# A change to a kernel

A Trainium2 kernel in raw Bass. Each change is traced through the code before it is run; then its result is given, and at the end why.

## The inputs

The reference program's inputs, by name, type and shape:

~~~text
x: float32 [128, 64, 256]
adj: int32 [128, 64, 64]
L0_gnn_W_proj: float32 [256, 256]
L0_gnn_W_att: float32 [8, 64]
L0_gnn_b_att: float32 [8]
L1_gnn_attn_w: float32 [3, 512]
L1_gnn_attn_b: float32 [3]
L1_gnn_W1: float32 [3, 256, 1024]
L1_gnn_b1: float32 [3, 1024]
L1_gnn_W2: float32 [3, 1024, 256]
L1_gnn_b2: float32 [3, 256]
L1_gnn_g1: float32 [3, 256]
L1_gnn_beta1: float32 [3, 256]
L1_gnn_g2: float32 [3, 256]
L1_gnn_beta2: float32 [3, 256]
~~~

## The kernel

This version passes the check below. Parts that the changes do not touch are left out, as marked.

~~~python
from contextlib import ExitStack
import concourse.bass as bass
from concourse import mybir
F32 = mybir.dt.float32
F32R = mybir.dt.float32r
I32 = mybir.dt.int32
ALU = mybir.AluOpType
ACT = mybir.ActivationFunctionType
AX = mybir.AxisListType.X
P = 128
NEG = -1e30
SLOPE = 0.2
EPS = 1e-5
def at_least(eng, sem, value):
    if not isinstance(value, int) or value > 0:
        eng.wait_ge(sem, value)
def pause(eng, sem, value, own):
    if not isinstance(value, int) or value > 0:
        eng.wait_ge(sem, value)
        eng.sem_inc(own, 1)
class Steps:
    def __init__(self, eng, sem, per):
        self.eng, self.sem, self.per, self.base, self.k = eng, sem, per, 0, 0
    def unit(self, n):
        assert self.k in (0, self.per), self.k
        self.base, self.k = n * self.per, 0
    def done(self, instruction):
        self.k += 1
        instruction.then_inc(self.sem, 1)
    def wait(self):
        self.eng.wait_ge(self.sem, self.base + self.k)
def graph_net(nc, x, adj, w_proj, w_att, b_att, attn_w, attn_b, w1, b1, w2, b2, g1, beta1, g2, beta2, out):
    B, N, D = x.shape
    H, K2 = w_att.shape
    HK = K2 // 2
    L, _, F = w1.shape
    NT = B * N // P
    GPT = P // N
    KD = D // P
    CF = F // P
    TG = 4
    NG = NT // TG
    TOK = TG * P
    QG = 4
    LAPS = NG // QG
    SLOTS = L * QG
    WC = D + 2 * H
    HC = HK + 1
    RING = 2
# ... lines 50 to 52 left out
    res_d = nc.dram_tensor("first_block_out", (P, NT, D), F32, kind="Internal").ap()
    act_d = nc.dram_tensor("second_block_in", (P, NT, D), F32, kind="Internal").ap()
    def row(ap, n):
        return ap.rearrange("(a n) -> a n", a=1).broadcast_to([P, n])
    ctx = ExitStack()
    with ctx:
        def sb(name, shape, dt=F32, where=None):
            return (where or ctx).enter_context(nc.sbuf_tensor(name, shape, dt))
        def sem(name):
            return ctx.enter_context(nc.semaphore(name))
        bank = [ctx.enter_context(nc.psum_tensor(f"bank{i}", [P, 512], F32)) for i in range(8)]
        ident = sb("ident", [P, P])
        node_of = sb("node_of", [P, N])
        same_graph = sb("same_graph", [P, P])
        minus_half = sb("minus_half", [P, TG])
# ... lines 68 to 77 left out
        with setup:
# ... lines 79 to 91 left out
            JOBS = [(l, which) for l in range(L) for which in (1, 2)]
            blk = setup.enter_context(nc.Block())
            @blk.sync
            def _(sp):
                with nc.allow_non_contiguous_dma(reason="small columns"):
                    for k in range(KD):
                        sp.dma_start(wcat[:, k, 0:D], w_proj[k * P:(k + 1) * P, :]).then_inc(s_cat, 16)
                    for i in range(2):
                        sp.dma_start(watt_row[:, i], w_att[:, i * HK:(i + 1) * HK].rearrange("(a h) k -> a h k", a=1)
                                     .broadcast_to([P, H, HK])).then_inc(s_cat, 16)
                    sp.dma_start(b1_raw[:], b1.rearrange("l (c p) -> p l c", p=P)).then_inc(s_col, 16)
                    sp.dma_start(g1_col[:], g1.rearrange("l (c p) -> p l c", p=P)).then_inc(s_col, 16)
                    sp.dma_start(beta1_col[:], beta1.rearrange("l (c p) -> p l c", p=P)).then_inc(s_col, 16)
                    for n, (l, which) in enumerate(JOBS):
                        if n >= 2:
                            sp.wait_ge(s_lo, n - 1 + 1)
                        if which == 1:
                            sp.dma_start(stage[:, n % 2, :].rearrange("p (c f) -> p c f", c=KD),
                                         w1[l].rearrange("(c p) f -> p c f", p=P)).then_inc(s_w[n % 2], 16)
                        else:
                            sp.dma_start(stage[:, n % 2, :].rearrange("p (c d) -> p c d", c=CF),
                                         w2[l].rearrange("(c p) d -> p c d", p=P)).then_inc(s_w[n % 2], 16)
            @blk.gpsimd
            def _(pool):
                pool.memset(ident[:], 0.0).then_inc(s_fill, 1)
                pool.memset(node_of[:], 0.0).then_inc(s_fill, 1)
                pool.memset(minus_half[:], -0.5).then_inc(s_const, 1)
                pool.wait_ge(s_fill, 2)
                pool.affine_select(out=ident[:], in_=ident[:], compare_op=ALU.not_equal, fill=1.0, base=0,
                                   pattern=[[-1, P]], channel_multiplier=1).then_inc(s_const, 1)
                pool.affine_select(out=node_of[:], in_=node_of[:], compare_op=ALU.not_equal, fill=1.0, base=0,
                                   pattern=[[-1, N]], channel_multiplier=1).then_inc(s_fill, 1)
                pool.wait_ge(s_fill, 3)
                pool.affine_select(out=node_of[:], in_=node_of[:], compare_op=ALU.not_equal, fill=1.0, base=-N,
                                   pattern=[[-1, N]], channel_multiplier=1).then_inc(s_const, 1)
                with nc.allow_non_contiguous_dma(reason="broadcast rows"):
                    for l in range(L):
                        for dst, src in ((g1_row, g1), (c1_row, beta1), (g2_row, g2), (beta2_row, beta2), (b2_row, b2)):
                            pool.dma_start(dst[:, l, :], row(src[l], D)).then_inc(s_rows, 16)
                        pool.dma_start(att_row[:, l].rearrange("p a d -> p (a d)"), row(attn_w[l], 2 * D)).then_inc(s_rows, 16)
                    pool.dma_start(attb_row[:], row(attn_b, L)).then_inc(s_rows, 16)
                    pool.dma_start(batt_row[:], row(b_att, H)).then_inc(s_rows, 16)
                pool.wait_ge(s_rows, 16 * (6 * L + 2))
                pool.tensor_tensor(c1_row[:], c1_row[:], b2_row[:], ALU.add).then_inc(s_const, 1)
            @blk.tensor
            def _(pe):
                pe.wait_ge(s_col, 48)
                for l in range(L):
                    n = 2 * l
                    pe.wait_ge(s_w[0], 16 * (l + 1))
                    for c in range(CF):
                        for k in range(KD):
                            mm = pe.matmul(bank[0][:, l * CF + c:l * CF + c + 1],
                                           stage[:, n % 2, k * F + c * P:k * F + (c + 1) * P], beta1_col[:, l, k:k + 1],
                                           start=(k == 0), stop=(k == KD - 1))
                    mm.then_inc(s_bias, 1)
            @blk.scalar
            def _(act):
                act.wait_ge(s_su, 2 * KD * 2)
                act.copy(wcat_hi[:], wcat[:]).then_inc(s_hi, 1)
                for n, (l, which) in enumerate(JOBS):
                    if which == 1:
                        act.wait_ge(s_scaled, (l + 1) * KD)
                        act.copy(w1_hi[:, l].rearrange("p c f -> p (c f)"), stage[:, n % 2, :]).then_inc(s_hi, 1)
                    else:
                        act.wait_ge(s_w[1], 16 * (l + 1))
                        act.copy(w2_hi[:, l].rearrange("p c f -> p (c f)"), stage[:, n % 2, :]).then_inc(s_hi, 1)
            @blk.vector
            def _(dve):
                dve.memset(same_graph[:], 0.0).then_inc(s_same, 1)
                dve.wait_ge(s_same, 1)
                for g in range(GPT):
                    dve.memset(same_graph[g * N:(g + 1) * N, g * N:(g + 1) * N], 1.0).then_inc(s_same, 1)
                dve.wait_ge(s_cat, 16 * (KD + 2))
                done = 0
                for k in range(KD):
                    for i in range(2):
                        if done:
                            dve.wait_ge(s_su, done)
                        dve.tensor_tensor(prod[:], wcat[:, k, 0:D].rearrange("p (h k) -> p h k", h=H), watt_row[:, i],
                                          ALU.mult).then_inc(s_su, 1)
                        dve.wait_ge(s_su, done + 1)
                        dve.tensor_reduce(wcat[:, k, D + i * H:D + (i + 1) * H], prod[:], AX, ALU.add).then_inc(s_su, 1)
                        done += 2
                dve.wait_ge(s_hi, 1)
                dve.tensor_tensor(wcat_lo[:], wcat[:], wcat_hi[:].bitcast(F32), ALU.subtract).then_inc(s_lo, 1)
                dve.wait_ge(s_col, 48)
                for n, (l, which) in enumerate(JOBS):
                    if which == 1:
                        dve.wait_ge(s_bias, l + 1)
                        dve.tensor_tensor(b1_col[:, l], bank[0][:, l * CF:(l + 1) * CF], b1_raw[:, l], ALU.add).then_inc(s_b1, 1)
                        for k in range(KD):
                            w = stage[:, n % 2, k * F:(k + 1) * F]
                            dve.tensor_scalar(w, w, g1_col[:, l, k:k + 1], None, ALU.mult).then_inc(s_scaled, 1)
                        dve.wait_ge(s_scaled, (l + 1) * KD)
                        hi, lo = w1_hi, w1_lo
                    else:
                        hi, lo = w2_hi, w2_lo
                    dve.wait_ge(s_hi, n + 2)
                    dve.tensor_tensor(lo[:, l].rearrange("p c f -> p (c f)"), stage[:, n % 2, :],
                                      hi[:, l].rearrange("p c f -> p (c f)").bitcast(F32), ALU.subtract).then_inc(s_lo, 1)
                dve.wait_ge(s_lo, len(JOBS) + 1)
        first = ExitStack()
        with first:
            XR = 16
            xin = sb("xin", [P, XR, D], where=first)
            adjin = sb("adjin", [P, XR, N], I32, where=first)
            hrelu = sb("hrelu", [P, 2, D], where=first)
            hT_hi, hT_lo = (sb(n, [P, 2, D], F32R, where=first) for n in ("hT_hi", "hT_lo"))
            xh = sb("xh", [P, 4, H, HC], where=first)
            a_src = sb("a_src", [P, 2, H], where=first)
            a_dst = sb("a_dst", [P, 2, H], where=first)
            dst_diag = sb("dst_diag", [P, H, N], where=first)
            no_edge = sb("no_edge", [P, N], where=first)
            masked, scored, leaky, shifted = (sb(n, [P, H, N], where=first) for n in ("masked", "scored", "leaky", "shifted"))
            top, top_s, top_l = (sb(n, [P, H], where=first) for n in ("top", "top_s", "top_l"))
# ... lines 208 to 211 left out
            x_res = sb("x_res", [P, 8, D], where=first)
            x_act = sb("x_act", [P, 8, D], where=first)
            stats = sb("stats", [P, 2, 6], where=first)
            mv = sb("mv", [P, 4, 2], where=first)
            rstd = sb("rstd", [P, 4, 1], where=first)
            nmr = sb("nmr", [P, 4, 1], where=first)
            mv2, rstd2, nmr2 = (sb(n, [P, 4, k], where=first) for n, k in (("mv2", 2), ("rstd2", 1), ("nmr2", 1)))
            vare, vare2 = (sb(n, [P, 4, 1], where=first) for n in ("vare", "vare2"))
# ... lines 220 to 229 left out
            HEAD, LAG = 12, 7
            def steps(eng, step):
                for tau in range(HEAD):
                    step(tau, tau)
                with eng.Fori(HEAD // 4, NT // 4) as i:
                    for t in range(4):
                        step(i * 4 + t, t)
                for tau in range(NT, NT + LAG):
                    step(tau, tau)
            def has(T):
                return not isinstance(T, int) or 0 <= T < NT
            @blk.sync
            def _(sp):
                def load_group(g, part):
                    pause(sp, q_ld, 32 * g, q_own_sp)
                    sp.dma_start(xin[:, part * 4:part * 4 + 4, :], x_v[:, bass.ts(g, 4), :]).then_inc(q_ld, 16)
                    sp.dma_start(adjin[:, part * 4:part * 4 + 4, :], adj_v[:, bass.ts(g, 4), :]).then_inc(q_ld, 16)
                def store_group(g, half):
                    pause(sp, q_res, 4 * g + 4, q_own_sp)
                    pause(sp, q_act, 4 * g + 4, q_own_sp)
                    pause(sp, q_st, 32 * g, q_own_sp)
                    sp.dma_start(res_d[:, bass.ts(g, 4), :], x_res[:, half * 4:half * 4 + 4, :]).then_inc(q_st, 16)
                    sp.dma_start(act_d[:, bass.ts(g, 4), :], x_act[:, half * 4:half * 4 + 4, :]).then_inc(q_st, 16)
                for g in range(4):
                    load_group(g, g)
                with sp.Fori(0, NG // 4 - 1) as i:
                    for part in range(4):
                        store_group(i * 4 + part, part % 2)
                        load_group(i * 4 + (part + 4), part)
                for g in range(NG - 4, NG):
                    store_group(g, g % 2)
                sp.wait_ge(q_st, 32 * NG)
            @blk.tensor
            def _(pe):
                def step(tau, t):
                    T, r = tau - 6, (t - 6)
                    if has(T):
                        pe.wait_ge(q_ev, 2 * T + 2)
                        pe.wait_ge(q_xh, T + 1)
                        at_least(pe, q_res, T)
                        for h in range(H):
                            mm = pe.matmul(bank[7][:, h * HC:(h + 1) * HC], weights_T[:, r % 2, h, :],
                                           xh[:, r % 4, h, :], start=True, stop=True)
                        mm.then_inc(q_ag, 1)
                    T, r = tau - 5, (t - 5)
                    if has(T):
                        pe.wait_ge(q_e, 2 * T + 2)
                        at_least(pe, q_ev, 2 * T)
                        for h in range(H):
                            mm = pe.transpose(bank[5 + h // 4][:, (h % 4) * P:(h % 4 + 1) * P], weights[:, h, :], ident[:])
                        mm.then_inc(q_wt, 1)
                    T, r = tau - 4, (t - 4)
                    if has(T):
                        pe.wait_ge(q_diag, T + 1)
                        at_least(pe, q_msk, T)
                        pe.matmul(bank[4][:], same_graph[:], dst_diag[:].rearrange("p h j -> p (h j)"),
                                  start=True, stop=True).then_inc(q_bc, 1)
                    T, r = tau - 3, (t - 3)
                    if has(T):
                        pe.wait_ge(q_lo, T + 1)
                        at_least(pe, q_xh, T - 1)
                        at_least(pe, q_asd, 2 * (T - 1))
                        for k in range(KD):
                            for p, (a, w) in enumerate(((hT_hi, wcat_hi), (hT_hi, wcat_lo), (hT_lo, wcat_hi))):
                                mm = pe.matmul(bank[2 + r % 2][:, 0:WC], a[:, r % 2, k * P:(k + 1) * P], w[:, k, :],
                                               start=(k == 0 and p == 0), stop=(k == KD - 1 and p == 2))
                        mm.then_inc(q_xp, 1)
                    T, r = tau - 2, (t - 2)
                    if has(T):
                        pe.wait_ge(q_h, T + 1)
                        at_least(pe, q_lo, T - 1)
                        for k in range(KD):
                            mm = pe.transpose(bank[r % 2][:, k * P:(k + 1) * P], hrelu[:, r % 2, k * P:(k + 1) * P], ident[:])
                        mm.then_inc(q_tr, 1)
                steps(pe, step)
            @blk.scalar
            def _(act):
                def step(tau, t):
                    T, r = tau - 7, (t - 7)
                    if has(T):
                        act.wait_ge(q_nmr2, T + 1)
                        if r % 4 == 0:
                            at_least(act, q_st, 8 * (T - 4))
                        act.activation(x_act[:, T % 8, :],
                                       x_res[:, T % 8, :], ACT.Relu,
                                       bias=nmr2[:, r % 4, :], scale=rstd2[:, r % 4, :]).then_inc(q_act, 1)
                    T, r = tau - 5, (t - 5)
                    if has(T):
                        act.wait_ge(q_wt, T + 1)
                        at_least(act, q_ag, T - 1)
                        for b in range(2):
                            act.copy(weights_T[:, r % 2, 4 * b:4 * b + 4, :].rearrange("p h i -> p (h i)"),
                                     bank[5 + b][:]).then_inc(q_ev, 1)
                    T, r = tau - 4, (t - 4)
                    if has(T):
                        act.wait_ge(q_d, T + 1)
                        at_least(act, q_wt, T)
                        if isinstance(T, int) and T == 0:
                            act.wait_ge(q_zero, 1)
                        for g in range(GPT):
                            act.activation(weights[g * N:(g + 1) * N, :, g * N:(g + 1) * N],
                                           shifted[g * N:(g + 1) * N], ACT.Exp).then_inc(q_e, 1)
                    T, r = tau - 3, (t - 3)
                    if has(T):
                        act.wait_ge(q_xp, T + 1)
                        at_least(act, q_ag, T - 3)
                        if isinstance(T, int) and T == 0:
                            act.wait_ge(q_zero, 2)
                        act.copy(xh[:, r % 4, :, 0:HK], bank[2 + r % 2][:, 0:D].rearrange("p (h k) -> p h k", h=H)).then_inc(q_xh, 1)
                    T, r = tau - 2, (t - 2)
                    if has(T):
                        act.wait_ge(q_tr, T + 1)
                        at_least(act, q_xp, T - 1)
                        act.copy(hT_hi[:, r % 2, :], bank[r % 2][:, 0:D]).then_inc(q_hi, 1)
                    T, r = tau - 1, (t - 1)
                    if has(T):
                        act.wait_ge(q_nmr, T + 1)
                        at_least(act, q_tr, T - 1)
                        act.activation(hrelu[:, r % 2, :], xin[:, T % XR, :], ACT.Relu,
                                       bias=nmr[:, r % 4, :], scale=rstd[:, r % 4, :]).then_inc(q_h, 1)
                steps(act, step)
            @blk.gpsimd
            def _(pool):
                def step(tau, t):
                    T, r = tau - 6, (t - 6)
                    if has(T):
                        pool.wait_ge(q_mv2, 2 * T + 2)
                        pool.tensor_tensor(rstd2[:, r % 4, :], vare2[:, r % 4, :], minus_half[:, 0:1], ALU.pow).then_inc(q_rs2, 1)
                    T, r = tau - 4, (t - 4)
                    if has(T):
                        pool.wait_ge(q_msk, T + 1)
                        at_least(pool, q_d, T)
                        pool.tensor_tensor(scored[:], masked[:], a_src[:, r % 2, :].unsqueeze(2).broadcast_to([P, H, N]),
                                           ALU.add).then_inc(q_sc, 1)
                    T, r = tau - 3, (t - 3)
                    if has(T):
                        pool.wait_ge(q_asd, 2 * T + 2)
                        at_least(pool, q_bc, T)
                        pool.tensor_tensor(dst_diag[:], node_of[:].unsqueeze(1).broadcast_to([P, H, N]),
                                           a_dst[:, r % 2, :].unsqueeze(2).broadcast_to([P, H, N]), ALU.mult).then_inc(q_diag, 1)
                    T, r = tau, t
                    if has(T):
                        pool.wait_ge(q_mv, 2 * T + 2)
                        pool.tensor_tensor(rstd[:, r % 4, :], vare[:, r % 4, :], minus_half[:, 0:1], ALU.pow).then_inc(q_rs, 1)
                steps(pool, step)
            @blk.vector
            def _(dve):
                dve.memset(weights[:], 0.0).then_inc(q_zero, 1)
                dve.memset(xh[:, :, :, HK:HC], 1.0).then_inc(q_zero, 1)
                score = Steps(dve, q_vs, 5)
                heads = Steps(dve, q_vh, 3)
                def step(tau, t):
                    T, r = tau - 7, (t - 7)
                    if has(T):
                        dve.wait_ge(q_rs2, T + 1)
                        dve.scalar_tensor_tensor(nmr2[:, r % 4, :], mv2[:, r % 4, 0:1], -1.0, rstd2[:, r % 4, :],
                                                 ALU.mult, ALU.mult).then_inc(q_nmr2, 1)
                    T, r = tau - 6, (t - 6)
                    if has(T):
                        heads.unit(T)
                        dve.wait_ge(q_ag, T + 1)
                        G = bank[7][:, 0:H * HC].rearrange("p (h k) -> p h k", h=H)
                        heads.done(dve.reciprocal(inv[:].unsqueeze(2), G[:, :, HK:HC]))
                        heads.wait()
                        heads.done(dve.scalar_tensor_tensor(headout[:].rearrange("p (h k) -> p h k", h=H), G[:, :, 0:HK],
                                                            0.0, inv[:].unsqueeze(2).broadcast_to([P, H, HK]),
                                                            ALU.max, ALU.mult))
                        heads.wait()
                        if r % 4 == 0:
                            at_least(dve, q_st, 8 * (T - 4))
                        xr = x_res[:, T % 8, :]
                        dve.tensor_tensor(xr, headout[:], xin[:, T % XR, :], ALU.add).then_inc(q_res, 1)
                        pause(dve, q_res, T + 1, q_own)
                        heads.done(dve.bn_stats(stats[:, 1, :], xr))
                        heads.wait()
                        dve.sem_inc(q_own, 1)
                        dve.bn_aggr(mv2[:, r % 4, :], stats[:, 1, :]).then_inc(q_mv2, 1)
                        dve.wait_ge(q_mv2, 2 * T + 1)
                        dve.tensor_scalar(vare2[:, r % 4, :], mv2[:, r % 4, 1:2], EPS, None, ALU.add).then_inc(q_mv2, 1)
                    T, r = tau - 4, (t - 4)
                    if has(T):
                        score.unit(T)
                        score.done(dve.tensor_scalar(no_edge[:], adjin[:, T % XR, :], 0.0, NEG, ALU.is_le, ALU.mult))
                        score.wait()
                        dve.wait_ge(q_bc, T + 1)
                        at_least(dve, q_sc, T)
                        dve.tensor_tensor(masked[:], bank[4][:].rearrange("p (h j) -> p h j", h=H),
                                          no_edge[:].unsqueeze(1).broadcast_to([P, H, N]), ALU.add).then_inc(q_msk, 1)
                        dve.wait_ge(q_msk, T + 1)
                        score.done(dve.tensor_reduce(top[:], masked[:], AX, ALU.max))
                        score.wait()
                        score.done(dve.tensor_tensor(top_s[:], top[:], a_src[:, r % 2, :], ALU.add))
                        score.wait()
                        score.done(dve.scalar_tensor_tensor(top_l[:], top_s[:], SLOPE, top_s[:], ALU.mult, ALU.max))
                        dve.wait_ge(q_sc, T + 1)
                        score.done(dve.scalar_tensor_tensor(leaky[:], scored[:], SLOPE, scored[:], ALU.mult, ALU.max))
                        score.wait()
                        at_least(dve, q_e, 2 * T)
                        dve.tensor_tensor(shifted[:], leaky[:], top_l[:].unsqueeze(2).broadcast_to([P, H, N]),
                                          ALU.subtract).then_inc(q_d, 1)
                    T, r = tau - 3, (t - 3)
                    if has(T):
                        dve.wait_ge(q_xh, T + 1)
                        at_least(dve, q_sc, T - 1)
                        at_least(dve, q_diag, T - 1)
                        X = bank[2 + r % 2]
                        dve.tensor_tensor(a_src[:, r % 2, :], X[:, D:D + H], batt_row[:], ALU.add).then_inc(q_asd, 1)
                        dve.tensor_copy(a_dst[:, r % 2, :], X[:, D + H:D + 2 * H]).then_inc(q_asd, 1)
                    T, r = tau - 2, (t - 2)
                    if has(T):
                        dve.wait_ge(q_hi, T + 1)
                        at_least(dve, q_xp, T - 1)
                        dve.tensor_tensor(hT_lo[:, r % 2, :], bank[r % 2][:, 0:D], hT_hi[:, r % 2, :].bitcast(F32),
                                          ALU.subtract).then_inc(q_lo, 1)
                    T, r = tau - 1, (t - 1)
                    if has(T):
                        dve.wait_ge(q_rs, T + 1)
                        dve.scalar_tensor_tensor(nmr[:, r % 4, :], mv[:, r % 4, 0:1], -1.0, rstd[:, r % 4, :],
                                                 ALU.mult, ALU.mult).then_inc(q_nmr, 1)
                    T, r = tau, t
                    if has(T):
                        if t % 4 == 0:
                            pause(dve, q_ld, 32 * (T // 4 + 1), q_own)
                        dve.bn_stats(stats[:, 0, :], xin[:, T % XR, :]).then_inc(q_s, 1)
                        pause(dve, q_s, T + 1, q_own)
                        dve.bn_aggr(mv[:, r % 4, :], stats[:, 0, :]).then_inc(q_mv, 1)
                        dve.wait_ge(q_mv, 2 * T + 1)
                        dve.tensor_scalar(vare[:, r % 4, :], mv[:, r % 4, 1:2], EPS, None, ALU.add).then_inc(q_mv, 1)
                steps(dve, step)
        projection.close()
        second = ExitStack()
        with second:
# ... lines 462 to 486 left out
            HID, FF = (bank[0], bank[1]), (bank[2], bank[3])
            SPREAD, ATT_T = bank[4], bank[5]
            AGG = NT_B = (bank[6], bank[7])
# ... lines 490 to 504 left out
            def laps(eng, before, lap):
                before()
                with eng.Fori(0, LAPS - 1) as i:
                    lap(i, False)
                lap(LAPS - 1, True)
            def layer_group(s):
                return s % SLOTS // QG, s % QG
            @blk.sync
            def _(sp):
                def load(lap, g):
                    n = lap * QG + g
                    sp.dma_start(x_cur[:, g], act_d[:, bass.ts(n, TG), :]).then_inc(s_in[g], 16)
                    sp.dma_start(adj_raw[:, g], adj_v[:, bass.ts(n, TG), :]).then_inc(s_in[g], 16)
                def load_res(lap, g):
                    n = lap * QG + g
                    sp.dma_start(x_fin[:, g % 2], res_d[:, bass.ts(n, TG), :]).then_inc(s_res[g % 2], 16)
                def before():
                    for g in range(QG):
                        load(0, g)
                    for g in range(2):
                        load_res(0, g)
                def refill(i, g, last):
                    if not last:
                        pause(sp, s_u, TG * (i * SLOTS + (L - 1) * QG + g + 1), s_own_sp)
                        load(i + 1, g)
                def put_out(i, g, last):
                    n = i * QG + g
                    pause(sp, s_fin, n + 3, s_own_sp)
                    sp.dma_start(out_v[:, bass.ts(n, TG), :], x_fin[:, g % 2]).then_inc(s_out[g % 2], 16)
                    pause(sp, s_out[g % 2], 16 * (i * (QG // 2) + g // 2 + 1), s_own_sp)
                    if g < 2:
                        load_res(i, g + 2)
                    elif not last:
                        load_res(i + 1, g - 2)
                def lap(i, last):
                    for g in range(3):
                        refill(i, g, last)
                    put_out(i, 0, last)
                    refill(i, 3, last)
                    for g in range(1, QG):
                        put_out(i, g, last)
                laps(sp, before, lap)
            @blk.tensor
            def _(pe):
                pe.sem_inc(s_ff, RING)
                def spread(V, s):
                    pe.wait_ge(s_dg, V + 1)
                    pe.matmul(SPREAD[:, 0:TG * N], same_graph[:], diag2[:].rearrange("p t j -> p (t j)"),
                              start=True, stop=True).then_inc(s_spread, 1)
                def turn_attn(V, s):
                    pe.wait_ge(s_at, GPT * (V + 1))
                    for t in range(TG):
                        mm = pe.transpose(ATT_T[:, t * P:(t + 1) * P], attn[:, t, :], ident[:])
                    mm.then_inc(s_atT, 1)
                def aggregate(V, s):
                    l, g = layer_group(s)
                    pe.wait_ge(s_atk, V + 1)
                    for t in range(TG):
                        mm = pe.matmul(AGG[t // 2][:, (t % 2) * D:(t % 2 + 1) * D], attn_T[:, t, :], x_cur[:, g, t, :],
                                       start=True, stop=True)
                    mm.then_inc(s_agg, 1)
                def turn_n(V, s):
                    for k in range(KD):
                        if k == 0:
                            pe.wait_ge(s_n, TG * (V + 1))
                        for t in range(TG):
                            mm = pe.transpose(NT_B[k][:, t * P:(t + 1) * P], n_tok[:, t, k * P:(k + 1) * P], ident[:])
                        mm.then_inc(s_nT, 1)
# ... lines 573 to 593 left out
                def before():
                    spread(0, 0)
                    turn_attn(0, 0)
                    aggregate(0, 0)
                    spread(1, 1)
                    turn_n(0, 0)
                def lap(i, last):
                    for s in range(SLOTS):
                        U = i * SLOTS + s
# ... lines 603 to 619 left out
            def _(act):
                act.sem_inc(s_gelu, 2)
                def gelu(U, s, c):
                    l, g = layer_group(s)
                    act.wait_ge(s_hid, CF * U + c + 1)
                    act.wait_ge(s_ff, CF * U + c + 1)
                    act.activation(hid[:, c % RING, :], HID[c % 2][:], ACT.Gelu, bias=b1_col[:, l, c:c + 1])
                    act.activation(hid_hi[:, c % RING, :], HID[c % 2][:], ACT.Gelu, bias=b1_col[:, l, c:c + 1]).then_inc(s_gelu, 1)
                def norm_y(U, par, ts):
                    for t in ts:
                        act.wait_ge(s_nmf, U + 1)
                        act.activation(y_tok[:, par, t, :], y_tok[:, par, t, :], ACT.Identity, bias=nm_f[:, t:t + 1],
                                       scale=rs_f[:, t:t + 1]).then_inc(s_yn, 1)
                def exp(V, s):
                    act.wait_ge(s_sh, V + 1)
                    at_least(act, s_atT, V)
                    for g in range(GPT):
                        act.activation(attn[g * N:(g + 1) * N, :, g * N:(g + 1) * N],
                                       shifted2[g * N:(g + 1) * N], ACT.Exp).then_inc(s_at, 1)
                def keep_attn(V, s):
                    act.wait_ge(s_atT, V + 1)
                    at_least(act, s_agg, V)
                    act.copy(attn_T[:].rearrange("p t i -> p (t i)"), ATT_T[:]).then_inc(s_atk, 1)
                def norm_n(V, s):
                    act.wait_ge(s_nma, V + 1)
                    for t in range(TG):
                        act.activation(n_tok[:, t, :], n_tok[:, t, :], ACT.Identity, bias=nm_a[:, t:t + 1],
                                       scale=rs_a[:, t:t + 1]).then_inc(s_n, 1)
                def split_n(V, s):
                    for k in range(KD):
                        act.wait_ge(s_nT, KD * V + k + 1)
                        act.copy(nT_hi[:, s % 2, k, :], NT_B[k][:]).then_inc(s_nhi, 1)
                def before():
                    act.wait_ge(s_zero, 1)
                    exp(0, 0)
                    keep_attn(0, 0)
                    norm_n(0, 0)
                    split_n(0, 0)
                    exp(1, 1)
                def lap(i, last):
                    for s in range(SLOTS):
                        U = i * SLOTS + s
                        nxt, nxt2 = not last or s + 1 < SLOTS, not last or s + 2 < SLOTS
                        for c in range(CF):
                            gelu(U, s, c)
                            if nxt and c == 0:
                                keep_attn(U + 1, s + 1)
                            if s > 0 and c in (2, 3):
                                norm_y(U - 1, (s - 1) % 2, range(2 * c - 4, 2 * c - 2))
                            if nxt and c == 6:
                                norm_n(U + 1, s + 1)
                            if nxt and c == CF - 1:
                                split_n(U + 1, s + 1)
                        if nxt2:
                            exp(U + 2, s + 2)
                    norm_y(i * SLOTS + SLOTS - 1, 1, range(TG))
                laps(act, before, lap)
            @blk.gpsimd
            def _(pool):
                pool.sem_inc(s_fin, 2)
                pool.sem_inc(s_x, 4)
                def rstd_of(dst, src, wait, count, done):
                    pool.wait_ge(wait, count)
                    pool.tensor_tensor(dst[:], src[:], minus_half[:], ALU.pow).then_inc(done, 1)
                def post(i, s, nxt):
                    l, g = layer_group(s)
                    U = i * SLOTS + s
                    pool.wait_ge(s_yn, TG * (U + 1))
                    y = y_tok[:, s % 2]
                    xg = x_cur[:, g] if l < L - 1 else y
                    pool.tensor_tensor(xg, y, g2_row[:, l].unsqueeze(1).broadcast_to([P, TG, D]), ALU.mult).then_inc(s_x, 1)
                    if nxt:
                        rstd_n(U + 2)
                    pool.wait_ge(s_x, 2 * U + 5)
                    pool.tensor_tensor(xg, xg, beta2_row[:, l].unsqueeze(1).broadcast_to([P, TG, D]), ALU.add).then_inc(s_x, 1)
                    if l == L - 1:
                        pool.wait_ge(s_x, 2 * U + 6)
                        pool.wait_ge(s_res[g % 2], 16 * (i * (QG // 2) + g // 2 + 1))
                        pool.tensor_tensor(x_fin[:, g % 2], x_fin[:, g % 2], y, ALU.add).then_inc(s_fin, 1)
                def make_base(V, s):
                    l, g = layer_group(s)
                    pool.wait_ge(s_n, TG * (V + 1))
                    pool.tensor_tensor(base[:, s % 2], n_tok[:], g1_row[:, l].unsqueeze(1).broadcast_to([P, TG, D]),
                                       ALU.mult).then_inc(s_base, 1)
                    pool.wait_ge(s_base, 2 * V + 1)
                    pool.tensor_tensor(base[:, s % 2], base[:, s % 2], c1_row[:, l].unsqueeze(1).broadcast_to([P, TG, D]),
                                       ALU.add).then_inc(s_base, 1)
                def rstd_n(V):
                    rstd_of(rs_a, ve_a, s_mva, (TG + 1) * (V + 1), s_rsa)
                def rstd_y(U):
                    rstd_of(rs_f, ve_f, s_mvf, (TG + 1) * (U + 1), s_rsf)
                def before():
                    rstd_n(0)
                    make_base(0, 0)
                def lap(i, last):
                    for s in range(SLOTS):
                        U, nxt = i * SLOTS + s, not last or s + 1 < SLOTS
                        if s > 0:
                            rstd_y(U - 1)
                            post(i, s - 1, nxt)
                        elif nxt:
                            rstd_n(U + 1)
                        if nxt:
                            make_base(U + 1, s + 1)
                    rstd_y(i * SLOTS + SLOTS - 1)
                    post(i, SLOTS - 1, False)
                laps(pool, before, lap)
            @blk.vector
            def _(dve):
# ... lines 729 to 731 left out
                def split(U, c):
                    dve.wait_ge(s_gelu, CF * U + c + 3)
                    dve.tensor_tensor(hid_lo[:, c % RING, :], hid[:, c % RING, :], hid_hi[:, c % RING, :].bitcast(F32),
                                      ALU.subtract).then_inc(s_split, 1)
                def take_y(i, s):
                    U = i * SLOTS + s
# ... lines 738 to 747 left out
                def stats_y(U, s):
                    for t in range(TG):
                        dve.wait_ge(s_y, TG * (U + 1) + t + 1)
                        dve.bn_stats(st_f[:, t, :], y_tok[:, s % 2, t, :]).then_inc(s_stf, 1)
                    pause(dve, s_stf, TG * U + TG, s_own)
                    for t in range(TG):
                        dve.bn_aggr(mv_f[:, t, :], st_f[:, t, :]).then_inc(s_mvf, 1)
                    dve.wait_ge(s_mvf, (TG + 1) * U + TG)
                    dve.tensor_scalar(ve_f[:].unsqueeze(2), mv_f[:, :, 1:2], EPS, None, ALU.add).then_inc(s_mvf, 1)
                def shift_y(U, s):
                    dve.wait_ge(s_rsf, U + 1)
                    dve.scalar_tensor_tensor(nm_f[:].unsqueeze(2), mv_f[:, :, 0:1], -1.0, rs_f[:].unsqueeze(2),
                                             ALU.mult, ALU.mult).then_inc(s_nmf, 1)
                def dots_of(i, s, ts):
                    l, g = layer_group(s)
                    V = i * SLOTS + s
# ... lines 764 to 774 left out
                def diagonal(i, s):
                    l, g = layer_group(s)
                    V = i * SLOTS + s
# ... lines 778 to 792 left out
                def scores(i, s):
                    l, g = layer_group(s)
                    V = i * SLOTS + s
# ... lines 796 to 814 left out
                def sums(V):
                    dve.wait_ge(s_at, GPT * (V + 1))
                    dve.tensor_reduce(row_sum[:], attn[:], AX, ALU.add).then_inc(s_inv, 1)
                    dve.wait_ge(s_inv, 2 * V + 1)
                    dve.reciprocal(row_inv[:], row_sum[:]).then_inc(s_inv, 1)
                def residual(i, s):
                    l, g = layer_group(s)
                    V = i * SLOTS + s
# ... lines 823 to 829 left out
                def stats_n(V):
                    for t in range(TG):
                        dve.wait_ge(s_u, TG * V + t + 1)
                        dve.bn_stats(st_a[:, t, :], n_tok[:, t, :]).then_inc(s_sta, 1)
                    pause(dve, s_sta, TG * V + TG, s_own)
                    for t in range(TG):
                        dve.bn_aggr(mv_a[:, t, :], st_a[:, t, :]).then_inc(s_mva, 1)
                    dve.wait_ge(s_mva, (TG + 1) * V + TG)
                    dve.tensor_scalar(ve_a[:].unsqueeze(2), mv_a[:, :, 1:2], EPS, None, ALU.add).then_inc(s_mva, 1)
                def shift_n(V):
                    dve.wait_ge(s_rsa, V + 1)
                    dve.scalar_tensor_tensor(nm_a[:].unsqueeze(2), mv_a[:, :, 0:1], -1.0, rs_a[:].unsqueeze(2),
                                             ALU.mult, ALU.mult).then_inc(s_nma, 1)
                def split_n(V, s):
                    for k in range(KD):
                        dve.wait_ge(s_nhi, KD * V + k + 1)
                        dve.tensor_tensor(nT_lo[:, s % 2, k, :], NT_B[k][:], nT_hi[:, s % 2, k, :].bitcast(F32),
                                          ALU.subtract).then_inc(s_nlo, 1)
                def before():
                    for V in range(2):
                        dots_of(0, V, range(TG))
                        diagonal(0, V)
                        scores(0, V)
                        if V == 0:
                            sums(0)
                            residual(0, 0)
                            stats_n(0)
                            shift_n(0)
                    split_n(0, 0)
                def lap(i, last):
                    for s in range(SLOTS):
                        U = i * SLOTS + s
# ... lines 862 to 896 left out
_INS = ['x', 'adj', 'L0_gnn_W_proj', 'L0_gnn_W_att', 'L0_gnn_b_att', 'L1_gnn_attn_w', 'L1_gnn_attn_b', 'L1_gnn_W1',
        'L1_gnn_b1', 'L1_gnn_W2', 'L1_gnn_b2', 'L1_gnn_g1', 'L1_gnn_beta1', 'L1_gnn_g2', 'L1_gnn_beta2']
_OUTS = [((128, 64, 256), 'float32')]
def kernel(**inputs):
# ... lines 901 to 906 left out
    for name in _INS:
        a = _np.ascontiguousarray(inputs[name])
        arrays[f"in_{name}_dram"] = a
        args.append(nc.dram_tensor(f"in_{name}_dram", a.shape, _mybir.dt.from_np(a.dtype), kind="ExternalInput").ap())
    for i, (shape, dtype) in enumerate(_OUTS):
        dt = _mybir.dt.from_np(_np.dtype(dtype))
        args.append(nc.dram_tensor(f"out_{i}_dram", shape, dt, kind="ExternalOutput").ap())
# ... lines 914 to 918 left out
~~~

## The check

Each version is built for the chip and then run in the instruction-level simulator with its race detector on. The run must end, and the outputs must be finite and agree with the reference within bounds. A version can fail by a data race, a semaphore race, a deadlock, NaN or inf, wrong values, a read of memory that it has not written, or a refusal by the build. The simulator fills memory that was never written with NaN and refuses most reads of bytes that still belong to an earlier tile.

## Change 1, to the kernel above

~~~diff
--- before.py
+++ after.py
@@ -262,6 +262,12 @@
             @blk.tensor
             def _(pe):
                 def step(tau, t):
+                    T, r = tau - 4, (t - 4)
+                    if has(T):
+                        pe.wait_ge(q_diag, T + 1)
+                        at_least(pe, q_msk, T)
+                        pe.matmul(bank[4][:], same_graph[:], dst_diag[:].rearrange("p h j -> p (h j)"),
+                                  start=True, stop=True).then_inc(q_bc, 1)
                     T, r = tau - 6, (t - 6)
                     if has(T):
                         pe.wait_ge(q_ev, 2 * T + 2)
@@ -278,12 +284,6 @@
                         for h in range(H):
                             mm = pe.transpose(bank[5 + h // 4][:, (h % 4) * P:(h % 4 + 1) * P], weights[:, h, :], ident[:])
                         mm.then_inc(q_wt, 1)
-                    T, r = tau - 4, (t - 4)
-                    if has(T):
-                        pe.wait_ge(q_diag, T + 1)
-                        at_least(pe, q_msk, T)
-                        pe.matmul(bank[4][:], same_graph[:], dst_diag[:].rearrange("p h j -> p (h j)"),
-                                  start=True, stop=True).then_inc(q_bc, 1)
                     T, r = tau - 3, (t - 3)
                     if has(T):
                         pe.wait_ge(q_lo, T + 1)
@@ -305,14 +305,6 @@
             @blk.scalar
             def _(act):
                 def step(tau, t):
-                    T, r = tau - 7, (t - 7)
-                    if has(T):
-                        act.wait_ge(q_nmr2, T + 1)
-                        if r % 4 == 0:
-                            at_least(act, q_st, 8 * (T - 4))
-                        act.activation(x_act[:, T % 8, :],
-                                       x_res[:, T % 8, :], ACT.Relu,
-                                       bias=nmr2[:, r % 4, :], scale=rstd2[:, r % 4, :]).then_inc(q_act, 1)
                     T, r = tau - 5, (t - 5)
                     if has(T):
                         act.wait_ge(q_wt, T + 1)
@@ -320,6 +312,24 @@
                         for b in range(2):
                             act.copy(weights_T[:, r % 2, 4 * b:4 * b + 4, :].rearrange("p h i -> p (h i)"),
                                      bank[5 + b][:]).then_inc(q_ev, 1)
+                    T, r = tau - 2, (t - 2)
+                    if has(T):
+                        act.wait_ge(q_tr, T + 1)
+                        at_least(act, q_xp, T - 1)
+                        act.copy(hT_hi[:, r % 2, :], bank[r % 2][:, 0:D]).then_inc(q_hi, 1)
+                    T, r = tau - 3, (t - 3)
+                    if has(T):
+                        act.wait_ge(q_xp, T + 1)
+                        at_least(act, q_ag, T - 3)
+                        if isinstance(T, int) and T == 0:
+                            act.wait_ge(q_zero, 2)
+                        act.copy(xh[:, r % 4, :, 0:HK], bank[2 + r % 2][:, 0:D].rearrange("p (h k) -> p h k", h=H)).then_inc(q_xh, 1)
+                    T, r = tau - 1, (t - 1)
+                    if has(T):
+                        act.wait_ge(q_nmr, T + 1)
+                        at_least(act, q_tr, T - 1)
+                        act.activation(hrelu[:, r % 2, :], xin[:, T % XR, :], ACT.Relu,
+                                       bias=nmr[:, r % 4, :], scale=rstd[:, r % 4, :]).then_inc(q_h, 1)
                     T, r = tau - 4, (t - 4)
                     if has(T):
                         act.wait_ge(q_d, T + 1)
@@ -329,48 +339,38 @@
                         for g in range(GPT):
                             act.activation(weights[g * N:(g + 1) * N, :, g * N:(g + 1) * N],
                                            shifted[g * N:(g + 1) * N], ACT.Exp).then_inc(q_e, 1)
-                    T, r = tau - 3, (t - 3)
-                    if has(T):
-                        act.wait_ge(q_xp, T + 1)
-                        at_least(act, q_ag, T - 3)
-                        if isinstance(T, int) and T == 0:
-                            act.wait_ge(q_zero, 2)
-                        act.copy(xh[:, r % 4, :, 0:HK], bank[2 + r % 2][:, 0:D].rearrange("p (h k) -> p h k", h=H)).then_inc(q_xh, 1)
-                    T, r = tau - 2, (t - 2)
-                    if has(T):
-                        act.wait_ge(q_tr, T + 1)
-                        at_least(act, q_xp, T - 1)
-                        act.copy(hT_hi[:, r % 2, :], bank[r % 2][:, 0:D]).then_inc(q_hi, 1)
-                    T, r = tau - 1, (t - 1)
-                    if has(T):
-                        act.wait_ge(q_nmr, T + 1)
-                        at_least(act, q_tr, T - 1)
-                        act.activation(hrelu[:, r % 2, :], xin[:, T % XR, :], ACT.Relu,
-                                       bias=nmr[:, r % 4, :], scale=rstd[:, r % 4, :]).then_inc(q_h, 1)
+                    T, r = tau - 7, (t - 7)
+                    if has(T):
+                        act.wait_ge(q_nmr2, T + 1)
+                        if r % 4 == 0:
+                            at_least(act, q_st, 8 * (T - 4))
+                        act.activation(x_act[:, T % 8, :],
+                                       x_res[:, T % 8, :], ACT.Relu,
+                                       bias=nmr2[:, r % 4, :], scale=rstd2[:, r % 4, :]).then_inc(q_act, 1)
                 steps(act, step)
             @blk.gpsimd
             def _(pool):
                 def step(tau, t):
-                    T, r = tau - 6, (t - 6)
-                    if has(T):
-                        pool.wait_ge(q_mv2, 2 * T + 2)
-                        pool.tensor_tensor(rstd2[:, r % 4, :], vare2[:, r % 4, :], minus_half[:, 0:1], ALU.pow).then_inc(q_rs2, 1)
                     T, r = tau - 4, (t - 4)
                     if has(T):
                         pool.wait_ge(q_msk, T + 1)
                         at_least(pool, q_d, T)
                         pool.tensor_tensor(scored[:], masked[:], a_src[:, r % 2, :].unsqueeze(2).broadcast_to([P, H, N]),
                                            ALU.add).then_inc(q_sc, 1)
+                    T, r = tau, t
+                    if has(T):
+                        pool.wait_ge(q_mv, 2 * T + 2)
+                        pool.tensor_tensor(rstd[:, r % 4, :], vare[:, r % 4, :], minus_half[:, 0:1], ALU.pow).then_inc(q_rs, 1)
+                    T, r = tau - 6, (t - 6)
+                    if has(T):
+                        pool.wait_ge(q_mv2, 2 * T + 2)
+                        pool.tensor_tensor(rstd2[:, r % 4, :], vare2[:, r % 4, :], minus_half[:, 0:1], ALU.pow).then_inc(q_rs2, 1)
                     T, r = tau - 3, (t - 3)
                     if has(T):
                         pool.wait_ge(q_asd, 2 * T + 2)
                         at_least(pool, q_bc, T)
                         pool.tensor_tensor(dst_diag[:], node_of[:].unsqueeze(1).broadcast_to([P, H, N]),
                                            a_dst[:, r % 2, :].unsqueeze(2).broadcast_to([P, H, N]), ALU.mult).then_inc(q_diag, 1)
-                    T, r = tau, t
-                    if has(T):
-                        pool.wait_ge(q_mv, 2 * T + 2)
-                        pool.tensor_tensor(rstd[:, r % 4, :], vare[:, r % 4, :], minus_half[:, 0:1], ALU.pow).then_inc(q_rs, 1)
                 steps(pool, step)
             @blk.vector
             def _(dve):
@@ -378,7 +378,45 @@
                 dve.memset(xh[:, :, :, HK:HC], 1.0).then_inc(q_zero, 1)
                 score = Steps(dve, q_vs, 5)
                 heads = Steps(dve, q_vh, 3)
+                def statistics(tau, t):
+                    T, r = tau - 1, (t - 1)
+                    if has(T):
+                        dve.wait_ge(q_rs, T + 1)
+                        dve.scalar_tensor_tensor(nmr[:, r % 4, :], mv[:, r % 4, 0:1], -1.0, rstd[:, r % 4, :],
+                                                 ALU.mult, ALU.mult).then_inc(q_nmr, 1)
+                    T, r = tau, t
+                    if has(T):
+                        if t % 4 == 0:
+                            pause(dve, q_ld, 32 * (T // 4 + 1), q_own)
+                        dve.bn_stats(stats[:, 0, :], xin[:, T % XR, :]).then_inc(q_s, 1)
+                        pause(dve, q_s, T + 1, q_own)
+                        dve.bn_aggr(mv[:, r % 4, :], stats[:, 0, :]).then_inc(q_mv, 1)
+                        dve.wait_ge(q_mv, 2 * T + 1)
+                        dve.tensor_scalar(vare[:, r % 4, :], mv[:, r % 4, 1:2], EPS, None, ALU.add).then_inc(q_mv, 1)
                 def step(tau, t):
+                    T, r = tau - 4, (t - 4)
+                    if has(T):
+                        score.unit(T)
+                        score.done(dve.tensor_scalar(no_edge[:], adjin[:, T % XR, :], 0.0, NEG, ALU.is_le, ALU.mult))
+                        score.wait()
+                        dve.wait_ge(q_bc, T + 1)
+                        at_least(dve, q_sc, T)
+                        dve.tensor_tensor(masked[:], bank[4][:].rearrange("p (h j) -> p h j", h=H),
+                                          no_edge[:].unsqueeze(1).broadcast_to([P, H, N]), ALU.add).then_inc(q_msk, 1)
+                        dve.wait_ge(q_msk, T + 1)
+                        score.done(dve.tensor_reduce(top[:], masked[:], AX, ALU.max))
+                    statistics(tau, t)
+                    if has(T):
+                        score.wait()
+                        score.done(dve.tensor_tensor(top_s[:], top[:], a_src[:, r % 2, :], ALU.add))
+                        score.wait()
+                        score.done(dve.scalar_tensor_tensor(top_l[:], top_s[:], SLOPE, top_s[:], ALU.mult, ALU.max))
+                        dve.wait_ge(q_sc, T + 1)
+                        score.done(dve.scalar_tensor_tensor(leaky[:], scored[:], SLOPE, scored[:], ALU.mult, ALU.max))
+                        score.wait()
+                        at_least(dve, q_e, 2 * T)
+                        dve.tensor_tensor(shifted[:], leaky[:], top_l[:].unsqueeze(2).broadcast_to([P, H, N]),
+                                          ALU.subtract).then_inc(q_d, 1)
                     T, r = tau - 7, (t - 7)
                     if has(T):
                         dve.wait_ge(q_rs2, T + 1)
@@ -406,27 +444,6 @@
                         dve.bn_aggr(mv2[:, r % 4, :], stats[:, 1, :]).then_inc(q_mv2, 1)
                         dve.wait_ge(q_mv2, 2 * T + 1)
                         dve.tensor_scalar(vare2[:, r % 4, :], mv2[:, r % 4, 1:2], EPS, None, ALU.add).then_inc(q_mv2, 1)
-                    T, r = tau - 4, (t - 4)
-                    if has(T):
-                        score.unit(T)
-                        score.done(dve.tensor_scalar(no_edge[:], adjin[:, T % XR, :], 0.0, NEG, ALU.is_le, ALU.mult))
-                        score.wait()
-                        dve.wait_ge(q_bc, T + 1)
-                        at_least(dve, q_sc, T)
-                        dve.tensor_tensor(masked[:], bank[4][:].rearrange("p (h j) -> p h j", h=H),
-                                          no_edge[:].unsqueeze(1).broadcast_to([P, H, N]), ALU.add).then_inc(q_msk, 1)
-                        dve.wait_ge(q_msk, T + 1)
-                        score.done(dve.tensor_reduce(top[:], masked[:], AX, ALU.max))
-                        score.wait()
-                        score.done(dve.tensor_tensor(top_s[:], top[:], a_src[:, r % 2, :], ALU.add))
-                        score.wait()
-                        score.done(dve.scalar_tensor_tensor(top_l[:], top_s[:], SLOPE, top_s[:], ALU.mult, ALU.max))
-                        dve.wait_ge(q_sc, T + 1)
-                        score.done(dve.scalar_tensor_tensor(leaky[:], scored[:], SLOPE, scored[:], ALU.mult, ALU.max))
-                        score.wait()
-                        at_least(dve, q_e, 2 * T)
-                        dve.tensor_tensor(shifted[:], leaky[:], top_l[:].unsqueeze(2).broadcast_to([P, H, N]),
-                                          ALU.subtract).then_inc(q_d, 1)
                     T, r = tau - 3, (t - 3)
                     if has(T):
                         dve.wait_ge(q_xh, T + 1)
@@ -441,20 +458,6 @@
                         at_least(dve, q_xp, T - 1)
                         dve.tensor_tensor(hT_lo[:, r % 2, :], bank[r % 2][:, 0:D], hT_hi[:, r % 2, :].bitcast(F32),
                                           ALU.subtract).then_inc(q_lo, 1)
-                    T, r = tau - 1, (t - 1)
-                    if has(T):
-                        dve.wait_ge(q_rs, T + 1)
-                        dve.scalar_tensor_tensor(nmr[:, r % 4, :], mv[:, r % 4, 0:1], -1.0, rstd[:, r % 4, :],
-                                                 ALU.mult, ALU.mult).then_inc(q_nmr, 1)
-                    T, r = tau, t
-                    if has(T):
-                        if t % 4 == 0:
-                            pause(dve, q_ld, 32 * (T // 4 + 1), q_own)
-                        dve.bn_stats(stats[:, 0, :], xin[:, T % XR, :]).then_inc(q_s, 1)
-                        pause(dve, q_s, T + 1, q_own)
-                        dve.bn_aggr(mv[:, r % 4, :], stats[:, 0, :]).then_inc(q_mv, 1)
-                        dve.wait_ge(q_mv, 2 * T + 1)
-                        dve.tensor_scalar(vare[:, r % 4, :], mv[:, r % 4, 1:2], EPS, None, ALU.add).then_inc(q_mv, 1)
                 steps(dve, step)
         projection.close()
         second = ExitStack()
~~~

### Trace

1. Hunks in order.
- PE: `bc` (bank[4], q_diag, q_msk, q_bc) moves to the front of `step`.
- ACT: order becomes ev(tau-5), hi(tau-2), xh(tau-3), h(tau-1), e(tau-4), act(tau-7). It touches banks 0-3, 5, 6, hT_hi, xh, hrelu, weights, x_act.
- Pool: order becomes sc(tau-4), rs(tau), rs2(tau-6), diag(tau-3).
- DVE: `statistics` holds nmr(tau-1) and the statistics of tau. The score unit moves first, split around `statistics`; then nmr2(tau-7), heads(tau-6), asd(tau-3), lo(tau-2).

2. Python names. `statistics` binds its own `T, r`, so the second `if has(T)` still sees T = tau-4. `score.done` runs for no_edge, top, top_s, top_l, leaky: five, matching `Steps(dve, q_vs, 5)`. At tau=0 the score parts are skipped and `statistics(0, 0)` runs.

3. PE progress at step tau. bc(tau-4) needs diag(tau-4), from Pool step tau-1, and `q_msk` T, from DVE step tau-1. ag needs ev(tau-6) and the residual of tau-7; wt needs e(tau-5); xp needs lo(tau-3), xh(tau-4) and asd(tau-4); tr needs h(tau-2). All come from steps at or before tau-1, so PE step tau needs nothing from step tau elsewhere.

4. Does another engine close a cycle within a step? ACT ev, hi and xh need only PE step tau plus older counts. DVE score part one needs q_bc and `q_sc` T (older). nmr needs rs(tau-1), from Pool step tau-1. Pool sc then needs q_msk, already issued by part one. DVE part two needs that q_sc and `q_e` 2T, from ACT step tau-1. Pool rs needs q_mv from `statistics`, ahead of part two. nmr2 needs rs2(tau-7), heads needs ag(tau-6), asd needs xh(tau-3), lo needs hi(tau-2); both ACT copies precede h and e. Pool rs2 needs heads, and diag needs asd. ACT h, e and act need nmr, shifted and nmr2. No cycle.

5. First, middle and last trips. At tau=4 bc(0) needs q_diag 1, set at step 3 after asd(0). At tau=20, score 16 waits for q_bc 17 from diag(16), Pool step 19. With N=64, NT=64: at tau=70 only nmr2(63) and act(63) remain, needing rs2(63) from step 69. These close.

6. Loads and stores. Statistics at T=16 waits for q_ld 160, group 4. SP loads it after store 0, which needs q_act 4; act(3) is ACT step 10. act(8) waits q_st 32, store 0 alone. No cycle. xin and adjin slots are refilled after q_res and q_act cover their readers.

7. PSUM reuse. bank[4] keeps `q_msk` T; banks 5/6 keep `q_ev` 2T; bank[7] keeps `q_res` T; banks 2/3 keep q_xh and q_asd of T-2; banks 0/1 keep q_lo. DVE reads banks 0-3 only after q_hi or q_xh, so ACT and DVE do not meet in a bank.

8. Do buffers without direct guards lose one? nmr(T) overwrites what h(T-4) read. DVE step T waited q_hi for T-2, which follows tr(T-2) and h(T-2). rs(T) is behind lo(T-3) by q_mv, hence h(T-3), covering rstd. vare is covered by `q_rs`.

9. rstd2 and nmr2: act(T-4) now ends ACT step T+3. rs2(T) follows heads(T), which waited ag(T), hence ev(T) in ACT step T+5. ACT is strict FIFO, so the earlier read is behind it. At T=63: act(59) is in step 66, ev(63) in step 68. nmr2(T) comes later still.

10. top_l(T) overwrites what shifted(T-1) reads. Formerly the q_xh wait sat behind e(T-1), since exp preceded xh; that chain is gone. Does another cover it? Both are DVE instructions; DVE is strict FIFO by the Trainium skill's queue description, and an operation normally starts after its predecessor's pipeline drains. That drain does not make a read-after-write safe. But `score.wait()` on no_edge(T), issued after shifted(T-1), stands before top_l(T).

11. DVE read-after-write. a_src(T) is read by top_s(T) after `q_bc` T+1, reached only through diag(T), which waited q_asd 2T+2. top is read after a `score.wait()` covering base+2. leaky(T) is written after q_sc T+1, whose Pool instruction waited q_d T. stats, mv and vare keep their waits.

12. Semaphores. Each moved count keeps its producer engine and order in T; q_zero waits still guard xh(0) and e(0). q_own receives only DVE increments. Operands are unchanged in dtype, memory and engine, so the build meets the same instructions.

13. Weighing: no cycle, lost guard or unwritten read was found. The riskiest access is the top_l overwrite, closed by FIFO order and the `score.wait()` after no_edge; next is rstd2, closed by heads waiting on ag and ev. The forecast is a pass.

Verdict before the run: it passes the check (chance of passing: 91 in 100).

### Result

The version passed the check.

## Why change 1 passed

A near version deadlocked:

~~~text
DeadlockException: Deadlock detected!
simulate(): machine quiescent with 7 timeline(s) still parked — deadlock:
  Core 0: PL waits for DVE, DVE waits for PL.
  The program has branches, so an instruction said to be still to come may never run.
  Core 0: PL is stuck at I-1519 (TensorTensor, kernel.py:357): q_mean_var2 (Sem142) is 0 and must be >= 2. DVE I-1858 (BNStatsAggregate, kernel.py:444) would add 1, but comes 9 instructions after I-1843, where DVE is stuck; 31 more instructions would add to it.
[cut]
~~~

From that version to this one:

~~~diff
--- before.py
+++ after.py
@@ -352,8 +352,4 @@
             def _(pool):
                 def step(tau, t):
-                    T, r = tau - 6, (t - 6)
-                    if has(T):
-                        pool.wait_ge(q_mv2, 2 * T + 2)
-                        pool.tensor_tensor(rstd2[:, r % 4, :], vare2[:, r % 4, :], minus_half[:, 0:1], ALU.pow).then_inc(q_rs2, 1)
                     T, r = tau - 4, (t - 4)
                     if has(T):
@@ -362,4 +358,12 @@
                         pool.tensor_tensor(scored[:], masked[:], a_src[:, r % 2, :].unsqueeze(2).broadcast_to([P, H, N]),
                                            ALU.add).then_inc(q_sc, 1)
+                    T, r = tau, t
+                    if has(T):
+                        pool.wait_ge(q_mv, 2 * T + 2)
+                        pool.tensor_tensor(rstd[:, r % 4, :], vare[:, r % 4, :], minus_half[:, 0:1], ALU.pow).then_inc(q_rs, 1)
+                    T, r = tau - 6, (t - 6)
+                    if has(T):
+                        pool.wait_ge(q_mv2, 2 * T + 2)
+                        pool.tensor_tensor(rstd2[:, r % 4, :], vare2[:, r % 4, :], minus_half[:, 0:1], ALU.pow).then_inc(q_rs2, 1)
                     T, r = tau - 3, (t - 3)
                     if has(T):
@@ -368,8 +372,4 @@
                         pool.tensor_tensor(dst_diag[:], node_of[:].unsqueeze(1).broadcast_to([P, H, N]),
                                            a_dst[:, r % 2, :].unsqueeze(2).broadcast_to([P, H, N]), ALU.mult).then_inc(q_diag, 1)
-                    T, r = tau, t
-                    if has(T):
-                        pool.wait_ge(q_mv, 2 * T + 2)
-                        pool.tensor_tensor(rstd[:, r % 4, :], vare[:, r % 4, :], minus_half[:, 0:1], ALU.pow).then_inc(q_rs, 1)
                 steps(pool, step)
             @blk.vector
~~~

The tightest place is the ring between Pool and DVE within one step. On DVE, score part two, at `dve.wait_ge(q_sc, T + 1)`, now stands ahead of heads(tau-6), which increments q_mv2. Pool therefore must issue sc(tau-4) before it waits `pool.wait_ge(q_mv2, 2 * T + 2)` for rs2(tau-6). This version does. Its sc needs only q_msk, given in score part one, and q_d from the previous step. The following rs(tau) needs q_mv, which `statistics(tau, t)` gives ahead of part two. Only then does Pool block on heads.

The near version kept rs2 first. At tau = 6 Pool waits for q_mv2 >= 2 from heads(0) and finds 0, exactly as the message says. The DVE instruction that would add 1, the `bn_aggr` of heads, is 9 instructions past where DVE is stuck. That stuck point is likely the wait for q_sc >= 3, since sc(2) stands behind rs2(0); the message does not name the semaphore. In the kernel before the change, rs2 could stand first because DVE ran heads ahead of the score unit.

The deciding rule comes from the code: each engine takes its waits in program order, so a producer must not stand behind a wait that its own result has to release. The message confirms it.

The trace in hindsight. The forecast was right. Step 4 decided it: it orders q_msk, sc, part two, heads and rs2, though it does not spell out that sc ahead of rs2 is what breaks the ring. Step 3 is false at "xp needs lo(tau-3), xh(tau-4) and asd(tau-4)". With T = tau-3, `at_least(pe, q_xh, T - 1)` asks for a count of tau-4, so the last one needed is xh(tau-5), and `2 * (T - 1)` likewise gives asd(tau-5). Step 7 has this right as T-2, and the slip made the need stricter, so no conclusion changed. The pass agrees with the absence of a cycle; the top_l argument of step 10 about a chip is not run.

To carry over. When units are reordered on one engine of a software pipeline, recheck each partner engine's order within the same step: a wait for a result that now comes later must not stand ahead of the instruction that releases the partner's earlier wait.
